# A change to a kernel

A Trainium2 kernel in Tile for eight cores. Each change is traced through the code before it is run; then its result is given, and at the end why.

## The inputs

From the reference program:

~~~python
kernel_name = 'mk_flamingo_gated_d1_seqx_r4_aeed24'
~~~

The reference program's inputs, by name, type and shape, before any split over the cores:

~~~text
x: bfloat16 [16, 256, 256]
ctx_1024: bfloat16 [16, 256, 256]
g_xattn: bfloat16 [1]
g_ffn: bfloat16 [1]
L0_xattn_w_q: bfloat16 [256, 256]
L0_xattn_b_q: bfloat16 [256]
L0_xattn_w_k: bfloat16 [256, 256]
L0_xattn_b_k: bfloat16 [256]
L0_xattn_w_v: bfloat16 [256, 256]
L0_xattn_b_v: bfloat16 [256]
L0_xattn_w_o: bfloat16 [256, 256]
L0_xattn_b_o: bfloat16 [256]
L0_ffn_conf_w: bfloat16 [8, 256]
L0_ffn_conf_b: bfloat16 [8]
L0_ffn_gate_w: bfloat16 [8, 1024, 256]
L0_ffn_up_w: bfloat16 [8, 1024, 256]
L0_ffn_down_w: bfloat16 [8, 256, 1024]
L0_ffn_wealth: bfloat16 [8]
~~~

## The kernel

This version passes the check below.

~~~python
import concourse.bass as bass
import concourse.tile as tile
from concourse import mybir
BF = mybir.dt.bfloat16
F32 = mybir.dt.float32
I32 = mybir.dt.int32
U32 = mybir.dt.uint32
ALU = mybir.AluOpType
ACTF = mybir.ActivationFunctionType
AX = mybir.AxisListType
PSUM = bass.MemoryType.PSUM
GROUPS = [list(range(8))]
ALL8 = ("core_a", "core_b", "hbm")
def input_shard_spec():
    return {
        "x": (ALL8, None, None),
        "ctx_1024": (ALL8, None, None),
        "L0_ffn_gate_w": (None, ALL8, None),
        "L0_ffn_up_w": (None, ALL8, None),
        "L0_ffn_down_w": (None, None, ALL8),
    }
def kernel(tc, ins, outs):
    nc = tc.nc
    from contextlib import ExitStack
    with ExitStack() as es:
        sb = es.enter_context(tc.tile_pool(name="sb", bufs=1))
        wk = es.enter_context(tc.tile_pool(name="wk", bufs=2))
        es1 = es.enter_context(ExitStack())
        p1 = es1.enter_context(tc.tile_pool(name="p1", bufs=1))
        def row(ap):
            return ap.rearrange("(o n) -> o n", o=1)
        x_sb = sb.tile([128, 4, 256], BF, name="x_sb")
        ctx_sb = p1.tile([128, 4, 256], BF, name="ctx_sb")
        nc.sync.dma_start(out=x_sb[:], in_=ins["x"][:].rearrange("b (t p) d -> p (b t) d", p=128))
        nc.scalar.dma_start(out=ctx_sb[:], in_=ins["ctx_1024"][:].rearrange("b (t p) d -> p (b t) d", p=128))
        wnat = {}
        for i, n in enumerate(("q", "k", "v", "o")):
            wnat[n] = p1.tile([128, 2, 256], BF, name=f"wnat_{n}")
            eng = nc.sync if i % 2 == 0 else nc.scalar
            eng.dma_start(out=wnat[n][:], in_=ins[f"L0_xattn_w_{n}"][:].rearrange("(o p) d -> p o d", p=128))
        brow = {}
        for n in ("q", "k"):
            brow[n] = sb.tile([1, 16, 32], BF, name=f"brow_{n}")
            nc.vector.memset(brow[n][:], 0.0)
            if n == "k":
                nc.vector.memset(brow[n][:, :, 16:17], 1.0)
            nc.sync.dma_start(out=brow[n][:, :, 0:16], in_=row(ins[f"L0_xattn_b_{n}"][:]).rearrange("o (h d) -> o h d", d=16))
        for n in ("v", "o"):
            brow[n] = sb.tile([1, 256], BF, name=f"brow_{n}")
            nc.sync.dma_start(out=brow[n][:], in_=row(ins[f"L0_xattn_b_{n}"][:]))
        gate_sb = p1.tile([128, 8, 256], BF, name="gate_sb")
        up_sb = p1.tile([128, 8, 256], BF, name="up_sb")
        down_sb = p1.tile([128, 8, 2, 128], BF, name="down_sb")
        nc.sync.dma_start(out=gate_sb[:], in_=ins["L0_ffn_gate_w"][:].rearrange("e p d -> p e d"))
        nc.scalar.dma_start(out=up_sb[:], in_=ins["L0_ffn_up_w"][:].rearrange("e p d -> p e d"))
        nc.sync.dma_start(out=down_sb[:], in_=ins["L0_ffn_down_w"][:].rearrange("e (o p) i -> p e o i", p=128))
        misc = sb.tile([1, 32], BF, name="misc")
        nc.sync.dma_start(out=misc[:, 0:1], in_=row(ins["g_xattn"][:]))
        nc.sync.dma_start(out=misc[:, 1:2], in_=row(ins["g_ffn"][:]))
        nc.sync.dma_start(out=misc[:, 8:16], in_=row(ins["L0_ffn_conf_b"][:]))
        nc.sync.dma_start(out=misc[:, 16:24], in_=row(ins["L0_ffn_wealth"][:]))
        conf_sb = sb.tile([8, 256], BF, name="conf_sb")
        nc.sync.dma_start(out=conf_sb[:], in_=ins["L0_ffn_conf_w"][:])
        identf = sb.tile([128, 128], F32, name="identf")
        ident = sb.tile([128, 128], BF, name="ident")
        nc.gpsimd.memset(identf[:], 0.0)
        nc.gpsimd.affine_select(out=identf[:], in_=identf[:], compare_op=ALU.not_equal, fill=1.0, base=0, pattern=[[-1, 128]], channel_multiplier=1)
        nc.vector.tensor_copy(out=ident[:], in_=identf[:])
        ones = sb.tile([1, 256], BF, name="ones")
        nc.vector.memset(ones[:], 1.0)
        onesf = sb.tile([1, 128], F32, name="onesf")
        nc.vector.memset(onesf[:], 1.0)
        miscf = sb.tile([1, 32], F32, name="miscf")
        nc.vector.tensor_copy(out=miscf[:, 0:2], in_=misc[:, 0:2])
        nc.vector.tensor_copy(out=miscf[:, 8:24], in_=misc[:, 8:24])
        mhalf = sb.tile([128, 1], F32, name="mhalf")
        nc.vector.memset(mhalf[:], -0.5)
        iota8 = sb.tile([128, 8], F32, name="iota8")
        nc.gpsimd.iota(iota8[:], pattern=[[1, 8]], base=0, channel_multiplier=0, allow_small_or_imprecise_dtypes=True)
        all_w = [sb.tile([128, 8, 1536], BF, name=f"all_w{k}") for k in range(4)]
        with tc.tile_pool(name="ps1", bufs=1, space=PSUM) as ps:
            def pE():
                return ps.tile([128, 1024], F32, name="pE", tag="E", bufs=2)
            def pM(shape=(128, 512), dt=F32):
                return ps.tile(list(shape), dt, name="pM", tag="M", bufs=2)
            def pA(shape, dt=F32):
                return ps.tile(list(shape), dt, name="pA", tag="A", bufs=1)
            def pT(shape, dt=BF):
                return ps.tile(list(shape), dt, name="pT", tag="T", bufs=1)
            wT = {}
            for n in ("q", "k", "v", "o"):
                pt = pM((128, 2, 256), BF)
                for ib in range(2):
                    for ob in range(2):
                        nc.tensor.transpose(pt[:, ib, ob * 128:(ob + 1) * 128], wnat[n][:, ob, ib * 128:(ib + 1) * 128], ident[:])
                if n in ("q", "k"):
                    wT[n] = sb.tile([128, 2, 16, 32], BF, name=f"wT_{n}")
                    nc.gpsimd.memset(wT[n][:], 0.0)
                    nc.vector.tensor_copy(out=wT[n][:, :, :, 0:16], in_=pt[:].rearrange("p i (h d) -> p i h d", d=16))
                else:
                    wT[n] = sb.tile([128, 2, 256], BF, name=f"wT_{n}")
                    nc.vector.tensor_copy(out=wT[n][:], in_=pt[:])
            gps = pT((128, 2), F32)
            nc.tensor.matmul(gps[:], lhsT=onesf[:], rhs=miscf[:, 0:2], start=True, stop=True)
            tg = sb.tile([128, 2], F32, name="tg")
            nc.scalar.activation(out=tg[:], in_=gps[:], func=ACTF.Tanh)
            def layernorm(src_tile, t, dst):
                st = wk.tile([128, 6], F32, name="ln_st", tag="ln_st")
                mv = wk.tile([128, 2], F32, name="ln_mv", tag="ln_mv")
                rs = wk.tile([128, 1], F32, name="ln_rs", tag="ln_rs")
                nc.vector.bn_stats(out=st[:], in_=src_tile[:, t, :])
                nc.vector.bn_aggr(out=mv[:], in_=st[:])
                nc.vector.tensor_scalar(rs[:], mv[:, 1:2], 1e-5, None, ALU.add)
                nc.gpsimd.tensor_tensor(out=rs[:], in0=rs[:], in1=mhalf[:], op=ALU.pow)
                nc.vector.tensor_scalar(dst, src_tile[:, t, :], mv[:, 0:1], rs[:], ALU.subtract, ALU.mult)
            xn = sb.tile([128, 4, 256], BF, name="xn")
            xnT, ctxT, qp, kp, va = [], [], [], [], []
            for b in range(2):
                pt = pM((128, 2, 256), BF)
                for qt in range(2):
                    layernorm(x_sb, 2 * b + qt, xn[:, 2 * b + qt, :])
                    for ib in range(2):
                        nc.tensor.transpose(pt[:, ib, qt * 128:(qt + 1) * 128], xn[:, 2 * b + qt, ib * 128:(ib + 1) * 128], ident[:])
                xt = p1.tile([128, 2, 256], BF, name=f"xnT{b}")
                nc.scalar.copy(out=xt[:], in_=pt[:])
                pt = pM((128, 2, 256), BF)
                for qt in range(2):
                    for ib in range(2):
                        nc.tensor.transpose(pt[:, ib, qt * 128:(qt + 1) * 128], ctx_sb[:, 2 * b + qt, ib * 128:(ib + 1) * 128], ident[:])
                ct = p1.tile([128, 2, 256], BF, name=f"ctxT{b}")
                nc.vector.tensor_copy(out=ct[:], in_=pt[:])
                def proj(n, src):
                    pe = pE()
                    for g in range(4):
                        o = pe[:, g * 256:(g + 1) * 256]
                        for ib in range(2):
                            nc.tensor.matmul(o, lhsT=wT[n][:, ib, g * 4:(g + 1) * 4, :].rearrange("p h d -> p (h d)"), rhs=src[:, ib, :], start=(ib == 0), stop=False)
                        nc.tensor.matmul(o, lhsT=brow[n][:, g * 4:(g + 1) * 4, :].rearrange("p h d -> p (h d)"), rhs=ones[:], start=False, stop=True)
                    return pe
                pe = proj("q", xt)
                q = p1.tile([128, 4, 256], BF, name=f"qp{b}")
                nc.scalar.activation(out=q[:].rearrange("p g n -> p (g n)"), in_=pe[:], func=ACTF.Copy, scale=0.25)
                pe = proj("k", ct)
                k = p1.tile([128, 4, 256], BF, name=f"kp{b}")
                nc.vector.tensor_copy(out=k[:].rearrange("p g n -> p (g n)"), in_=pe[:])
                v = p1.tile([128, 2, 16, 17], BF, name=f"va{b}")
                nc.gpsimd.memset(v[:, :, :, 16:17], 1.0)
                pv = pM((128, 2, 256))
                for kt in range(2):
                    for ib in range(2):
                        nc.tensor.matmul(pv[:, kt, :], lhsT=ct[:, ib, kt * 128:(kt + 1) * 128], rhs=wT["v"][:, ib, :], start=(ib == 0), stop=False)
                    nc.tensor.matmul(pv[:, kt, :], lhsT=ones[:, 0:128], rhs=brow["v"][:], start=False, stop=True)
                nc.scalar.copy(out=v[:, :, :, 0:16], in_=pv[:].rearrange("p t (h d) -> p t h d", d=16))
                xnT.append(xt); ctxT.append(ct); qp.append(q); kp.append(k); va.append(v)
            my_w = [p1.tile([128, 1536], BF, name=f"my_w{k}") for k in range(4)]
            for e in range(8):
                pt = pM((128, 768), BF)
                for ib in range(2):
                    nc.tensor.transpose(pt[:, ib * 128:(ib + 1) * 128], gate_sb[:, e, ib * 128:(ib + 1) * 128], ident[:])
                    nc.tensor.transpose(pt[:, 256 + ib * 128:256 + (ib + 1) * 128], up_sb[:, e, ib * 128:(ib + 1) * 128], ident[:])
                    nc.tensor.transpose(pt[:, 512 + ib * 128:512 + (ib + 1) * 128], down_sb[:, e, ib, :], ident[:])
                nc.vector.tensor_copy(out=my_w[e // 2][:, (e % 2) * 768:(e % 2 + 1) * 768], in_=pt[:])
            with tc.collective(replica_groups=GROUPS, shared_outs=[w[:] for w in all_w], sems=4) as cc:
                for k in range(4):
                    inc = cc.remote_dma_broadcast_einops(all_w[k][:], my_w[k][:], remote_sem=cc.sems[k], repeat="R p f -> S p R f")
                    cc.wait_inc(cc.sems[k], inc, acquire=[all_w[k][:]])
            x1 = sb.tile([128, 4, 256], F32, name="x1")
            for b in range(2):
                mpad = p1.tile([128, 2, 16, 32], BF, name=f"mpad{b}")
                nc.gpsimd.memset(mpad[:], 0.0)
                att = p1.tile([128, 2, 256], BF, name=f"att{b}")
                for g in range(4):
                    for j in range(4):
                        h = g * 4 + j
                        pm = pM((128, 2, 256))
                        r = slice(32 * j, 32 * j + 32)
                        for qt in range(2):
                            nc.tensor.matmul(pm[:, qt, :], lhsT=qp[b][r, g, qt * 128:(qt + 1) * 128], rhs=kp[b][r, g, :], start=True, stop=True)
                        nc.vector.tensor_reduce(out=mpad[:, :, h, 16:17].rearrange("p t o -> p (t o)"), in_=pm[:], axis=AX.X, op=ALU.max, negate=True)
                    mt = pT((128, 256))
                    for qt in range(2):
                        nc.tensor.transpose(mt[:, qt * 128:(qt + 1) * 128], mpad[:, qt, g * 4:(g + 1) * 4, :].rearrange("p h d -> p (h d)"), ident[:])
                    qa = wk.tile([128, 256], BF, name="qa", tag="qa")
                    nc.vector.tensor_tensor(out=qa[:], in0=mt[:], in1=qp[b][:, g, :], op=ALU.add)
                    pa = pA((128, 2, 4, 17))
                    for jp in range(2):
                        pe = pE()
                        pev = pe[:].rearrange("p (j k q) -> p j k q", j=2, k=2)
                        for jj in range(2):
                            r = slice(32 * (2 * jp + jj), 32 * (2 * jp + jj) + 32)
                            for kb in range(2):
                                nc.tensor.matmul(pev[:, jj, kb, :], lhsT=kp[b][r, g, kb * 128:(kb + 1) * 128], rhs=qa[r, :], start=True, stop=True)
                        pt_ = wk.tile([128, 2, 2, 256], BF, name="pexp", tag="pexp", bufs=3)
                        nc.scalar.activation(out=pt_[:].rearrange("p j k q -> p (j k q)"), in_=pe[:], func=ACTF.Exp)
                        for jj in range(2):
                            j = 2 * jp + jj
                            for qt in range(2):
                                for kb in range(2):
                                    nc.tensor.matmul(pa[:, qt, j, :], lhsT=pt_[:, jj, kb, qt * 128:(qt + 1) * 128], rhs=va[b][:, kb, g * 4 + j, :], start=(kb == 0), stop=(kb == 1))
                    rc = wk.tile([128, 2, 4, 1], F32, name="rc", tag="rc")
                    nc.vector.reciprocal(out=rc[:], in_=pa[:, :, :, 16:17])
                    for qt in range(2):
                        nc.vector.tensor_tensor(
                            out=att[:, qt, g * 64:(g + 1) * 64].rearrange("p (h d) -> p h d", d=16),
                            in0=pa[:, qt, :, 0:16], in1=rc[:, qt].to_broadcast([128, 4, 16]), op=ALU.mult)
                pt = pM((128, 2, 256), BF)
                for qt in range(2):
                    for ib in range(2):
                        nc.tensor.transpose(pt[:, ib, qt * 128:(qt + 1) * 128], att[:, qt, ib * 128:(ib + 1) * 128], ident[:])
                aT = wk.tile([128, 2, 256], BF, name="aT", tag="aT")
                nc.scalar.copy(out=aT[:], in_=pt[:])
                po = pM((128, 2, 256))
                for qt in range(2):
                    for ib in range(2):
                        nc.tensor.matmul(po[:, qt, :], lhsT=aT[:, ib, qt * 128:(qt + 1) * 128], rhs=wT["o"][:, ib, :], start=(ib == 0), stop=False)
                    nc.tensor.matmul(po[:, qt, :], lhsT=ones[:, 0:128], rhs=brow["o"][:], start=False, stop=True)
                nc.vector.scalar_tensor_tensor(out=x1[:, 2 * b:2 * b + 2, :], in0=po[:], scalar=tg[:, 0:1], in1=x_sb[:, 2 * b:2 * b + 2, :], op0=ALU.mult, op1=ALU.add)
            xf = sb.tile([128, 4, 256], F32, name="xf")
            xTf = sb.tile([128, 2, 512], F32, name="xTf")
            xTb = sb.tile([128, 2, 512], BF, name="xTb")
            for t in range(4):
                layernorm(x1, t, xf[:, t, :])
                pt = pM((128, 2, 128))
                for ib in range(2):
                    nc.tensor.transpose(pt[:, ib, :], xf[:, t, ib * 128:(ib + 1) * 128], identf[:])
                nc.vector.tensor_copy(out=xTf[:, :, t * 128:(t + 1) * 128], in_=pt[:])
                nc.scalar.copy(out=xTb[:, :, t * 128:(t + 1) * 128], in_=pt[:])
            conf_f = sb.tile([8, 256], F32, name="conf_f")
            nc.vector.tensor_copy(out=conf_f[:], in_=conf_sb[:])
            pc = pT((128, 2, 8), F32)
            for ib in range(2):
                nc.tensor.transpose(pc[:, ib, :], conf_f[:, ib * 128:(ib + 1) * 128], identf[0:8, 0:8])
            confT = sb.tile([128, 2, 8], F32, name="confT")
            nc.vector.tensor_copy(out=confT[:], in_=pc[:])
            pw = pT((128, 8), F32)
            nc.tensor.matmul(pw[:], lhsT=onesf[:], rhs=miscf[:, 16:24], start=True, stop=True)
            wealth = sb.tile([128, 8], F32, name="wealth")
            nc.vector.tensor_copy(out=wealth[:], in_=pw[:])
            pl = pA((128, 4, 8))
            for t in range(4):
                for ib in range(2):
                    nc.tensor.matmul(pl[:, t, :], lhsT=xTf[:, ib, t * 128:(t + 1) * 128], rhs=confT[:, ib, :], start=(ib == 0), stop=False)
                nc.tensor.matmul(pl[:, t, :], lhsT=onesf[:], rhs=miscf[:, 8:16], start=False, stop=True)
            bids = sb.tile([128, 4, 8], F32, name="bids")
            nc.scalar.activation(out=bids[:], in_=pl[:], func=ACTF.Tanh, scale=0.5)
            nc.vector.tensor_scalar(bids[:], bids[:], 0.5, 0.5, ALU.mult, ALU.add)
            for t in range(4):
                nc.vector.tensor_tensor(out=bids[:, t, :], in0=bids[:, t, :], in1=wealth[:], op=ALU.mult)
            top = sb.tile([128, 4, 8], F32, name="top")
            idx = sb.tile([128, 4, 8], U32, name="idx")
            for t in range(4):
                nc.vector.max(out=top[:, t, :], in_=bids[:, t, :])
                nc.vector.max_index(out=idx[:, t, :], in_max=top[:, t, :], in_values=bids[:, t, :])
            idxf = sb.tile([128, 4, 2], F32, name="idxf")
            nc.vector.tensor_copy(out=idxf[:], in_=idx[:, :, 0:2])
            dw = sb.tile([128, 4, 1], F32, name="dw")
            w12 = sb.tile([128, 4, 2], F32, name="w12")
            nc.vector.tensor_tensor(out=dw[:], in0=top[:, :, 1:2], in1=top[:, :, 0:1], op=ALU.subtract)
            nc.scalar.activation(out=dw[:], in_=dw[:], func=ACTF.Exp)
            nc.vector.tensor_scalar(w12[:, :, 0:1], dw[:], 1.0, None, ALU.add)
            nc.vector.reciprocal(out=w12[:, :, 0:1], in_=w12[:, :, 0:1])
            nc.vector.tensor_tensor(out=w12[:, :, 1:2], in0=dw[:], in1=w12[:, :, 0:1], op=ALU.mult)
            nc.vector.tensor_scalar(w12[:], w12[:], tg[:, 1:2], None, ALU.mult)
            comb = sb.tile([128, 4, 8], F32, name="comb")
            tmp8 = sb.tile([128, 4, 8], F32, name="tmp8")
            for t in range(4):
                nc.vector.tensor_scalar(comb[:, t, :], iota8[:], idxf[:, t, 0:1], w12[:, t, 0:1], ALU.is_equal, ALU.mult)
                nc.vector.tensor_scalar(tmp8[:, t, :], iota8[:], idxf[:, t, 1:2], w12[:, t, 1:2], ALU.is_equal, ALU.mult)
            nc.vector.tensor_tensor(out=comb[:], in0=comb[:], in1=tmp8[:], op=ALU.add)
            pcT = pM((8, 512))
            for t in range(4):
                nc.tensor.transpose(pcT[:, t * 128:(t + 1) * 128], comb[:, t, :], identf[:])
            combT = sb.tile([8, 512], BF, name="combT")
            nc.vector.tensor_copy(out=combT[:], in_=pcT[:])
            sel8 = sb.tile([8, 8, 128], BF, name="sel8")
            for e in range(8):
                nc.vector.tensor_copy(out=sel8[:, e, :], in_=ident[0:8, e:e + 1].to_broadcast([8, 128]))
        es1.close()
        p2 = es.enter_context(tc.tile_pool(name="p2", bufs=1, reuse_waits="tile"))
        with tc.tile_pool(name="ps2", bufs=1, space=PSUM, reuse_waits="tile") as ps:
            yT = ps.tile([128, 2, 512], F32, name="yT", tag="y", bufs=1)
            for e in range(8):
                k, eo = e // 2, (e % 2) * 768
                pwb = ps.tile([128, 512], F32, name="pwb", tag="o", bufs=1)
                nc.tensor.matmul(pwb[:], lhsT=sel8[:, e, :], rhs=combT[:], start=True, stop=True)
                wb = wk.tile([128, 512], BF, name="wb", tag="wb")
                nc.scalar.copy(out=wb[:], in_=pwb[:])
                for r in range(8):
                    pg = ps.tile([128, 512], F32, name="pg", tag="g", bufs=2)
                    pu = ps.tile([128, 512], F32, name="pu", tag="u", bufs=2)
                    for ib in range(2):
                        nc.tensor.matmul(pg[:], lhsT=all_w[k][:, r, eo + ib * 128:eo + (ib + 1) * 128], rhs=xTb[:, ib, :], start=(ib == 0), stop=(ib == 1))
                    for ib in range(2):
                        nc.tensor.matmul(pu[:], lhsT=all_w[k][:, r, eo + 256 + ib * 128:eo + 256 + (ib + 1) * 128], rhs=xTb[:, ib, :], start=(ib == 0), stop=(ib == 1))
                    sg = wk.tile([128, 512], BF, name="sg", tag="sg", bufs=3)
                    nc.scalar.activation(out=sg[:], in_=pg[:], func=ACTF.Silu)
                    hw = wk.tile([128, 512], BF, name="hw", tag="hw", bufs=3)
                    nc.vector.tensor_tensor(out=hw[:], in0=pu[:], in1=sg[:], op=ALU.mult)
                    h2 = wk.tile([128, 512], BF, name="h2", tag="h2", bufs=3)
                    nc.vector.tensor_tensor(out=h2[:], in0=hw[:], in1=wb[:], op=ALU.mult)
                    for ob in range(2):
                        nc.tensor.matmul(yT[:, ob, :], lhsT=all_w[k][:, r, eo + 512 + ob * 128:eo + 512 + (ob + 1) * 128], rhs=h2[:], start=(e == 0 and r == 0), stop=(e == 7 and r == 7))
            ysb = p2.tile([128, 2, 512], F32, name="ysb")
            nc.vector.tensor_copy(out=ysb[:], in_=yT[:])
            res = p2.tile([128, 4, 256], BF, name="res")
            for t in range(4):
                po = ps.tile([128, 256], F32, name="po", tag="g", bufs=2)
                for ob in range(2):
                    nc.tensor.transpose(po[:, ob * 128:(ob + 1) * 128], ysb[:, ob, t * 128:(t + 1) * 128], identf[:])
                nc.vector.tensor_tensor(out=res[:, t, :], in0=po[:], in1=x1[:, t, :], op=ALU.add)
            every = p2.tile([128, 8, 1024], BF, name="every")
            with tc.collective(replica_groups=GROUPS, shared_outs=[every[:]], sems=1) as cc:
                inc = cc.remote_dma_broadcast_einops(every[:], res[:].rearrange("p t d -> p (t d)"), remote_sem=cc.sems[0], repeat="R p f -> S p R f")
                cc.wait_inc(cc.sems[0], inc, acquire=[every[:]])
            ov = outs[0][:].rearrange("(r b) (t p) d -> p r (b t) d", r=8, p=128)
            for r in range(8):
                eng = nc.sync if r % 2 == 0 else nc.scalar
                eng.dma_start(out=ov[:, r], in_=every[:, r, :].rearrange("p (t d) -> p t d", d=256))
~~~

## The check

Each version is built for the chip and then run in the instruction-level simulator with its race detector on. The run must end, and the outputs must be finite and agree with the reference within bounds. A version can fail by a data race, a semaphore race, a deadlock, NaN or inf, wrong values, a read of memory that it has not written, or a refusal by the build. The simulator fills memory that was never written with NaN and refuses most reads of bytes that still belong to an earlier tile. Tile gives a tile its slot at its first write; tiles of one tag take their slots in the order in which the code first writes them, while other ready work may be reordered; a deadlock over slots is found when the kernel is built. The race detector takes semaphore waits and drains, with what follows from them, as order. Queue order serves between TensorE's matmuls and transposes, except in the row-tile case below; on another engine it does not order a compute instruction's write after an earlier compute instruction's read, whatever the distance. It also counts as data races, when nothing orders them, two engines on one PSUM bank and 32-partition quadrant, reads included; two matmuls from different row tiles of one tiling mode into one bank and quadrant; and two Pool instructions in which different Q7 cores both read or both write the same 16 partitions, the cores being counted from each operand's start partition. A wait on an engine's compute instruction covers its earlier compute instructions. Most reads of SBUF or PSUM bytes last written under another tensor's name are refused, padding included.

## Change 1, to the kernel above

~~~diff
--- before.py
+++ after.py
@@ -1,8 +1,10 @@
 import concourse.bass as bass
 import concourse.tile as tile
-from concourse import mybir
+from concourse import dve_ops, mybir
 BF = mybir.dt.bfloat16
 F32 = mybir.dt.float32
+F16 = mybir.dt.float16
+ENGS = [mybir.EngineType.PE, mybir.EngineType.Activation, mybir.EngineType.DVE]
 I32 = mybir.dt.int32
 U32 = mybir.dt.uint32
 ALU = mybir.AluOpType
@@ -75,8 +77,14 @@
         nc.vector.tensor_copy(out=miscf[:, 8:24], in_=misc[:, 8:24])
         mhalf = sb.tile([128, 1], F32, name="mhalf")
         nc.vector.memset(mhalf[:], -0.5)
-        iota8 = sb.tile([128, 8], F32, name="iota8")
-        nc.gpsimd.iota(iota8[:], pattern=[[1, 8]], base=0, channel_multiplier=0, allow_small_or_imprecise_dtypes=True)
+        iota8 = sb.tile([128, 4, 2, 8], F32, name="iota8")
+        nc.gpsimd.iota(iota8[:], pattern=[[0, 4], [0, 2], [1, 8]], base=0, channel_multiplier=0, allow_small_or_imprecise_dtypes=True)
+        slots = sb.tile([128, 1024], F16, name="slots")
+        nc.gpsimd.iota(slots[:], pattern=[[1, 1024]], base=1, channel_multiplier=0, allow_small_or_imprecise_dtypes=True)
+        onesb = sb.tile([128, 128], BF, name="onesb")
+        nc.gpsimd.memset(onesb[:], 1.0)
+        tri = sb.tile([128, 128], BF, name="tri")
+        nc.gpsimd.affine_select(out=tri[:], in_=onesb[:], compare_op=ALU.is_gt, fill=0.0, base=0, pattern=[[1, 128]], channel_multiplier=-1)
         all_w = [sb.tile([128, 8, 1536], BF, name=f"all_w{k}") for k in range(4)]
         with tc.tile_pool(name="ps1", bufs=1, space=PSUM) as ps:
             def pE():
@@ -215,16 +223,16 @@
                         nc.tensor.matmul(po[:, qt, :], lhsT=aT[:, ib, qt * 128:(qt + 1) * 128], rhs=wT["o"][:, ib, :], start=(ib == 0), stop=False)
                     nc.tensor.matmul(po[:, qt, :], lhsT=ones[:, 0:128], rhs=brow["o"][:], start=False, stop=True)
                 nc.vector.scalar_tensor_tensor(out=x1[:, 2 * b:2 * b + 2, :], in0=po[:], scalar=tg[:, 0:1], in1=x_sb[:, 2 * b:2 * b + 2, :], op0=ALU.mult, op1=ALU.add)
-            xf = sb.tile([128, 4, 256], F32, name="xf")
-            xTf = sb.tile([128, 2, 512], F32, name="xTf")
-            xTb = sb.tile([128, 2, 512], BF, name="xTb")
+            xf = p1.tile([128, 4, 256], F32, name="xf")
+            xb = sb.tile([128, 4, 256], BF, name="xb")
+            xTf = p1.tile([128, 2, 512], F32, name="xTf")
             for t in range(4):
                 layernorm(x1, t, xf[:, t, :])
+                nc.scalar.copy(out=xb[:, t, :], in_=xf[:, t, :])
                 pt = pM((128, 2, 128))
                 for ib in range(2):
                     nc.tensor.transpose(pt[:, ib, :], xf[:, t, ib * 128:(ib + 1) * 128], identf[:])
                 nc.vector.tensor_copy(out=xTf[:, :, t * 128:(t + 1) * 128], in_=pt[:])
-                nc.scalar.copy(out=xTb[:, :, t * 128:(t + 1) * 128], in_=pt[:])
             conf_f = sb.tile([8, 256], F32, name="conf_f")
             nc.vector.tensor_copy(out=conf_f[:], in_=conf_sb[:])
             pc = pT((128, 2, 8), F32)
@@ -244,69 +252,154 @@
             bids = sb.tile([128, 4, 8], F32, name="bids")
             nc.scalar.activation(out=bids[:], in_=pl[:], func=ACTF.Tanh, scale=0.5)
             nc.vector.tensor_scalar(bids[:], bids[:], 0.5, 0.5, ALU.mult, ALU.add)
-            for t in range(4):
-                nc.vector.tensor_tensor(out=bids[:, t, :], in0=bids[:, t, :], in1=wealth[:], op=ALU.mult)
+            nc.vector.tensor_tensor(out=bids[:], in0=bids[:], in1=wealth[:].rearrange("p (o e) -> p o e", o=1).to_broadcast([128, 4, 8]), op=ALU.mult)
             top = sb.tile([128, 4, 8], F32, name="top")
             idx = sb.tile([128, 4, 8], U32, name="idx")
             for t in range(4):
                 nc.vector.max(out=top[:, t, :], in_=bids[:, t, :])
                 nc.vector.max_index(out=idx[:, t, :], in_max=top[:, t, :], in_values=bids[:, t, :])
-            idxf = sb.tile([128, 4, 2], F32, name="idxf")
-            nc.vector.tensor_copy(out=idxf[:], in_=idx[:, :, 0:2])
             dw = sb.tile([128, 4, 1], F32, name="dw")
             w12 = sb.tile([128, 4, 2], F32, name="w12")
             nc.vector.tensor_tensor(out=dw[:], in0=top[:, :, 1:2], in1=top[:, :, 0:1], op=ALU.subtract)
             nc.scalar.activation(out=dw[:], in_=dw[:], func=ACTF.Exp)
+            idxf = sb.tile([128, 4, 2, 1], F32, name="idxf")
+            nc.vector.tensor_copy(out=idxf[:], in_=idx[:, :, 0:2].rearrange("p t (k o) -> p t k o", o=1))
+            oh = sb.tile([128, 4, 2, 8], BF, name="oh")
+            nc.vector.tensor_tensor(out=oh[:], in0=iota8[:], in1=idxf[:].to_broadcast([128, 4, 2, 8]), op=ALU.is_equal)
+            sel = sb.tile([128, 4, 8], BF, name="sel")
+            nc.vector.tensor_tensor(out=sel[:], in0=oh[:, :, 0, :], in1=oh[:, :, 1, :], op=ALU.add)
+            before = sb.tile([128, 4, 8], BF, name="before")
+            pre = sb.tile([128, 4, 16], BF, name="pre")
+            to = sb.tile([128, 2, 8], BF, name="to")
+            nc.gpsimd.memset(before[:, 0, :], 0.0)
+            nc.gpsimd.memset(pre[:], 0.0)
+            for t in range(3):
+                nc.vector.tensor_tensor(out=before[:, t + 1, :], in0=before[:, t, :], in1=sel[:, t, :], op=ALU.add)
+            nc.vector.tensor_tensor(out=to[:, 0, :], in0=before[:, 3, :], in1=sel[:, 3, :], op=ALU.add)
+            nc.vector.tensor_tensor(out=pre[:, 0, 8:16], in0=before[:, 3, :], in1=sel[:, 3, :], op=ALU.add)
+            nc.vector.tensor_tensor(out=pre[:, 1, 8:16], in0=pre[:, 0, 7:15], in1=pre[:, 0, 6:14], op=ALU.add)
+            nc.vector.tensor_tensor(out=pre[:, 2, 8:16], in0=pre[:, 1, 8:16], in1=pre[:, 1, 6:14], op=ALU.add)
+            nc.vector.tensor_tensor(out=to[:, 1, :], in0=pre[:, 2, 8:16], in1=pre[:, 2, 4:12], op=ALU.add)
+            pns = pT((128, 16), F32)
+            nc.tensor.matmul(pns[:], lhsT=onesb[:], rhs=to[:].rearrange("p a e -> p (a e)"), start=True, stop=True)
+            prk = pA((128, 4, 8))
+            nc.tensor.matmul(prk[:].rearrange("p t e -> p (t e)"), lhsT=tri[:], rhs=sel[:].rearrange("p t e -> p (t e)"), start=True, stop=False)
+            nc.tensor.matmul(prk[:].rearrange("p t e -> p (t e)"), lhsT=onesb[:], rhs=before[:].rearrange("p t e -> p (t e)"), start=False, stop=True)
+            ns = sb.tile([128, 16], I32, name="ns")
+            nc.vector.tensor_scalar(ns[:, 0:8], pns[:, 0:8], 1.0, None, ALU.max)
+            nc.vector.tensor_copy(out=ns[:, 8:16], in_=pns[:, 8:16])
+            rk = sb.tile([128, 4, 8], F32, name="rk")
+            nc.vector.scalar_tensor_tensor(out=rk[:], in0=prk[:], scalar=1.0, in1=sel[:], op0=ALU.add, op1=ALU.mult)
+            base = sb.tile([128, 1, 8], F32, name="base")
+            nc.vector.tensor_copy(out=base[:, 0, :], in_=pns[:, 8:16])
+            place = sb.tile([128, 4, 1, 8], F32, name="place")
+            nc.vector.tensor_tensor(out=place[:, :, 0, :], in0=rk[:], in1=base[:].to_broadcast([128, 4, 8]), op=ALU.add)
+            prod = sb.tile([128, 4, 2, 8], F32, name="prod")
+            pos = sb.tile([128, 4, 2], F32, name="pos")
+            nc.vector.tensor_tensor(out=prod[:], in0=oh[:], in1=place[:].to_broadcast([128, 4, 2, 8]), op=ALU.mult)
+            nc.vector.tensor_reduce(out=pos[:], in_=prod[:], axis=AX.X, op=ALU.add)
             nc.vector.tensor_scalar(w12[:, :, 0:1], dw[:], 1.0, None, ALU.add)
             nc.vector.reciprocal(out=w12[:, :, 0:1], in_=w12[:, :, 0:1])
             nc.vector.tensor_tensor(out=w12[:, :, 1:2], in0=dw[:], in1=w12[:, :, 0:1], op=ALU.mult)
             nc.vector.tensor_scalar(w12[:], w12[:], tg[:, 1:2], None, ALU.mult)
-            comb = sb.tile([128, 4, 8], F32, name="comb")
-            tmp8 = sb.tile([128, 4, 8], F32, name="tmp8")
-            for t in range(4):
-                nc.vector.tensor_scalar(comb[:, t, :], iota8[:], idxf[:, t, 0:1], w12[:, t, 0:1], ALU.is_equal, ALU.mult)
-                nc.vector.tensor_scalar(tmp8[:, t, :], iota8[:], idxf[:, t, 1:2], w12[:, t, 1:2], ALU.is_equal, ALU.mult)
-            nc.vector.tensor_tensor(out=comb[:], in0=comb[:], in1=tmp8[:], op=ALU.add)
-            pcT = pM((8, 512))
-            for t in range(4):
-                nc.tensor.transpose(pcT[:, t * 128:(t + 1) * 128], comb[:, t, :], identf[:])
-            combT = sb.tile([8, 512], BF, name="combT")
-            nc.vector.tensor_copy(out=combT[:], in_=pcT[:])
-            sel8 = sb.tile([8, 8, 128], BF, name="sel8")
-            for e in range(8):
-                nc.vector.tensor_copy(out=sel8[:, e, :], in_=ident[0:8, e:e + 1].to_broadcast([8, 128]))
         es1.close()
         p2 = es.enter_context(tc.tile_pool(name="p2", bufs=1, reuse_waits="tile"))
+        w2 = es.enter_context(tc.tile_pool(name="w2", bufs=2, reuse_waits="tile"))
+        why = "counts of 512 tokens, clamped to 1 or more, and their prefix sums"
+        vals = []
+        for i in range(4):
+            lim = (1, 512) if i < 2 else (0, 1024)
+            vals += nc.values_load_multi_w_load_instructions(ns[0:1, 4 * i:4 * i + 4], engines=ENGS, min_val=lim[0], max_val=lim[1], skip_runtime_bounds_check_because=why)[1]
+        num, off = vals[:8], vals[8:]
+        regs = {}
+        for eng in (nc.tensor, nc.scalar, nc.vector):
+            regs[eng] = [eng.shape_register(e) for e in range(8)]
+            for e in range(8):
+                eng.move_shape([regs[eng][e]], [[(1, num[e])]])
         with tc.tile_pool(name="ps2", bufs=1, space=PSUM, reuse_waits="tile") as ps:
-            yT = ps.tile([128, 2, 512], F32, name="yT", tag="y", bufs=1)
+            ya = p2.tile([128, 1536], BF, name="ya")
+            yb = p2.tile([128, 1536], BF, name="yb")
+            picks, xgs = {}, {}
+            def shaped(ap, eng, e):
+                return ap.shape_from_register(regs[eng][e])
+            def mark(e):
+                picks[e] = w2.tile([128, 4, 512], BF, name="picks", tag="picks")
+                for t in range(4):
+                    nc.vector.tensor_scalar(shaped(picks[e][:, t, :], nc.vector, e), shaped(slots[:, 0:512], nc.vector, e), rk[:, t, e:e + 1], None, ALU.is_equal)
+            def gather(e):
+                px = ps.tile([128, 2, 512], F32, name="px", tag="s", bufs=1)
+                for t in range(4):
+                    for ib in range(2):
+                        nc.tensor.matmul(shaped(px[:, ib, :], nc.tensor, e), lhsT=xb[:, t, ib * 128:(ib + 1) * 128], rhs=shaped(picks[e][:, t, :], nc.tensor, e), start=(t == 0), stop=(t == 3))
+                xgs[e] = w2.tile([128, 2, 512], BF, name="xg", tag="xg")
+                nc.scalar.activation(out=shaped(xgs[e][:, 0, :], nc.scalar, e), in_=shaped(px[:, 0, :], nc.scalar, e), func=ACTF.Copy)
+                nc.vector.tensor_copy(out=shaped(xgs[e][:, 1, :], nc.vector, e), in_=shaped(px[:, 1, :], nc.vector, e))
+            wsel = p2.tile([128, 4, 1024], BF, name="wsel")
+            wselT = p2.tile([128, 8, 512], BF, name="wselT")
+            def weigh(t):
+                half = w2.tile([128, 2, 1024], BF, name="half", tag="half", bufs=1)
+                for k in range(2):
+                    nc.vector.tensor_scalar(half[:, k, :], slots[:], pos[:, t, k:k + 1], w12[:, t, k:k + 1], ALU.is_equal, ALU.mult)
+                nc.vector.tensor_tensor(out=wsel[:, t, :], in0=half[:, 0, :], in1=half[:, 1, :], op=ALU.add)
+            def turn(c):
+                pt = ps.tile([128, 512], BF, name="pwT", tag="s", bufs=1)
+                for t in range(4):
+                    nc.tensor.transpose(pt[:, t * 128:(t + 1) * 128], wsel[:, t, c * 128:(c + 1) * 128], ident[:])
+                nc.scalar.copy(out=wselT[:, c, :], in_=pt[:])
+            yps = ps.tile([128, 2, 512], F32, name="yps", tag="y", bufs=1)
+            for ob in range(2):
+                nc.vector.memset(yps[:, ob, :], 0.0)
+            mark(0)
+            gather(0)
+            pend = []
+            def down(e, r, h):
+                k, eo = e // 2, (e % 2) * 768
+                for ob in range(2):
+                    nc.tensor.matmul(shaped(yps[:, ob, :], nc.tensor, e), lhsT=all_w[k][:, r, eo + 512 + ob * 128:eo + 512 + (ob + 1) * 128], rhs=shaped(h[:], nc.tensor, e), start=(r == 0), stop=(r == 7))
+                if r == 7:
+                    nc.scalar.copy(out=ya[:, bass.ds(off[e], 512)], in_=yps[:, 0, :])
+                    nc.vector.tensor_copy(out=yb[:, bass.ds(off[e], 512)], in_=yps[:, 1, :])
             for e in range(8):
                 k, eo = e // 2, (e % 2) * 768
-                pwb = ps.tile([128, 512], F32, name="pwb", tag="o", bufs=1)
-                nc.tensor.matmul(pwb[:], lhsT=sel8[:, e, :], rhs=combT[:], start=True, stop=True)
-                wb = wk.tile([128, 512], BF, name="wb", tag="wb")
-                nc.scalar.copy(out=wb[:], in_=pwb[:])
                 for r in range(8):
                     pg = ps.tile([128, 512], F32, name="pg", tag="g", bufs=2)
                     pu = ps.tile([128, 512], F32, name="pu", tag="u", bufs=2)
                     for ib in range(2):
-                        nc.tensor.matmul(pg[:], lhsT=all_w[k][:, r, eo + ib * 128:eo + (ib + 1) * 128], rhs=xTb[:, ib, :], start=(ib == 0), stop=(ib == 1))
-                    for ib in range(2):
-                        nc.tensor.matmul(pu[:], lhsT=all_w[k][:, r, eo + 256 + ib * 128:eo + 256 + (ib + 1) * 128], rhs=xTb[:, ib, :], start=(ib == 0), stop=(ib == 1))
-                    sg = wk.tile([128, 512], BF, name="sg", tag="sg", bufs=3)
-                    nc.scalar.activation(out=sg[:], in_=pg[:], func=ACTF.Silu)
-                    hw = wk.tile([128, 512], BF, name="hw", tag="hw", bufs=3)
-                    nc.vector.tensor_tensor(out=hw[:], in0=pu[:], in1=sg[:], op=ALU.mult)
-                    h2 = wk.tile([128, 512], BF, name="h2", tag="h2", bufs=3)
-                    nc.vector.tensor_tensor(out=h2[:], in0=hw[:], in1=wb[:], op=ALU.mult)
-                    for ob in range(2):
-                        nc.tensor.matmul(yT[:, ob, :], lhsT=all_w[k][:, r, eo + 512 + ob * 128:eo + 512 + (ob + 1) * 128], rhs=h2[:], start=(e == 0 and r == 0), stop=(e == 7 and r == 7))
-            ysb = p2.tile([128, 2, 512], F32, name="ysb")
-            nc.vector.tensor_copy(out=ysb[:], in_=yT[:])
+                        nc.tensor.matmul(shaped(pg[:], nc.tensor, e), lhsT=all_w[k][:, r, eo + ib * 128:eo + (ib + 1) * 128], rhs=shaped(xgs[e][:, ib, :], nc.tensor, e), start=(ib == 0), stop=(ib == 1))
+                    for ib in range(2):
+                        nc.tensor.matmul(shaped(pu[:], nc.tensor, e), lhsT=all_w[k][:, r, eo + 256 + ib * 128:eo + 256 + (ib + 1) * 128], rhs=shaped(xgs[e][:, ib, :], nc.tensor, e), start=(ib == 0), stop=(ib == 1))
+                    sg = w2.tile([128, 512], BF, name="sg", tag="sg", bufs=3)
+                    nc.scalar.activation(out=shaped(sg[:], nc.scalar, e), in_=shaped(pg[:], nc.scalar, e), func=ACTF.Silu)
+                    h = w2.tile([128, 512], BF, name="h", tag="h", bufs=4)
+                    nc.vector.custom_op(dve_ops.TENSOR_MUL_SAT, out=shaped(h[:], nc.vector, e), in0=shaped(pu[:], nc.vector, e), in1=shaped(sg[:], nc.vector, e), s0=3e38, s1=-3e38)
+                    pend.append((e, r, h))
+                    if len(pend) > 2:
+                        down(*pend.pop(0))
+                    if r == 3 and e < 7:
+                        mark(e + 1)
+                    if r == 5 and e < 7:
+                        gather(e + 1)
+                if e < 4:
+                    weigh(e)
+                else:
+                    turn(2 * e - 8)
+                    turn(2 * e - 7)
+            while pend:
+                down(*pend.pop(0))
+            yn = p2.tile([128, 8, 2, 128], BF, name="yn")
+            for c in range(8):
+                pt = ps.tile([128, 2, 128], BF, name="pyn", tag="gu"[c % 2], bufs=2)
+                for ob, y in enumerate((ya, yb)):
+                    nc.tensor.transpose(pt[:, ob, :], y[:, c * 128:(c + 1) * 128], ident[:])
+                if c % 2:
+                    nc.scalar.copy(out=yn[:, c], in_=pt[:])
+                else:
+                    nc.vector.tensor_copy(out=yn[:, c], in_=pt[:])
             res = p2.tile([128, 4, 256], BF, name="res")
             for t in range(4):
-                po = ps.tile([128, 256], F32, name="po", tag="g", bufs=2)
-                for ob in range(2):
-                    nc.tensor.transpose(po[:, ob * 128:(ob + 1) * 128], ysb[:, ob, t * 128:(t + 1) * 128], identf[:])
+                po = ps.tile([128, 256], F32, name="po", tag="gu"[t % 2], bufs=2)
+                for c in range(8):
+                    nc.tensor.matmul(po[:], lhsT=wselT[:, c, t * 128:(t + 1) * 128], rhs=yn[:, c].rearrange("p o d -> p (o d)"), start=(c == 0), stop=(c == 7))
                 nc.vector.tensor_tensor(out=res[:, t, :], in0=po[:], in1=x1[:, t, :], op=ALU.add)
             every = p2.tile([128, 8, 1024], BF, name="every")
             with tc.collective(replica_groups=GROUPS, shared_outs=[every[:]], sems=1) as cc:
~~~

### Trace

1. Hunks in order.
 - Header: adds `dve_ops`, `F16`, and `ENGS` (PE, Activation, DVE).
 - Constants: `iota8` grows to [128,4,2,8]. New `slots` (F16, 1..1024), `onesb`, `tri`.
 - Norm: `xf` and `xTf` move to `p1`. `xb` (BF, token-major) replaces `xTb`.
 - Routing: one-hot `oh`, `sel`, `before`, `pre`, `to`; PSUM `pns` (tag T) and `prk` (tag A); `ns` (I32), `rk`, `base`, `place`, `pos`. `comb`, `combT` and `sel8` go.
 - Pools and registers: `w2`; 16 loaded values, 8 shape registers on each of three engines.
 - Expert phase: `mark`, `gather`, `weigh`, `turn`, delayed `down`, PSUM tags s, y, g, u; `ya`/`yb` at a runtime offset.
 - Tail: `yn` transposes, then `po` as eight accumulating matmuls.

2. `tri`: the `affine_select` expression is j - p, kept where it is > 0. With `lhsT=tri`, output row j sums rows p < j, an exclusive rank. `before[:, t]` holds the per-partition counts of tiles 0..t-1, and `onesb` sums them over partitions. `prk` is thus the number of earlier tokens of that expert. First matmul `start=True`, second `start=False`, same columns and bank: it accumulates.

3. Prefix sums, with c[e] at `pre[:,0,8+e]`. Row 1 at 8+e is c[e-1]+c[e-2]. Row 2 is c[e-1]..c[e-4], as `pre[:, 1, 6:14]` reads the memset zeros at 6 and 7. `to[:,1,e]` adds `pre[:, 2, 4:12]`, whose 4..7 are zero, giving c[e-1]..c[e-8]. For e=7 it is c[0..6]; for e=0 it is 0. The values are at most 8 per partition, exact in BF. `pns` is at most 1024, exact in F32 and in I32.

4. Who writes `before[:,0]` and the rest of `pre`? Two Pool memsets of different tiles, both starting at partition 0, so each core keeps its own partitions. The later DVE writes overlap the `pre` memset and get a tracked dependency. Unwritten bytes: `before` rows 1..3 are written by the three adds, and both halves of `to` and of `ns` are written.

5. Positions. `rk` = (rank+1)*sel, and 0 where unselected. `slots[:,0:512]` is 1..512, so 0 never matches and rank n matches column n. `place` = rk + base; the product with `oh` and the reduction give base+rank+1 for each of the two picks. Against `slots` 1..1024 this names column base+rank. F16 holds integers to 2048 exactly. Each token picks two distinct indices, so one expert has at most 512 tokens and the total is 1024. Broadcast shapes agree: [128,4,2,1], [128,4,1,8] and [128,1,8] each widen only unit dims.

6. Operand legality. `pns` and `prk` are read by DVE, one PSUM tensor each, with `sel` in SBUF. `shaped(pu)` is PSUM with `sg` in SBUF: one PSUM input. PSUM writes by DVE are the F32 memsets of `yps`. No Pool instruction names PSUM. All new DVE inputs start at partition 0, so the quadrant rule stays quiet.

7. Does a shaped access leave unwritten columns that something reads? With n = num[e]: `picks` n columns written, n read by the matmul; `px` n written, n read; `xg`, `pg`, `pu`, `sg`, `h` likewise, all under register e. The only full-width read is `in_=yps[:, 0, :]` and its twin. Both banks were first filled by `nc.vector.memset(yps[:, ob, :], 0.0)`, so columns beyond n hold zeros or an earlier expert's finite sums. This closes.

8. Empty expert: count 0 becomes n=1. No `rk` equals slot 1, so `picks` is zero there and the result column is zero. It is stored at off[e], which equals off[e+1], and the next expert overwrites it. For e=7, off=1024 and nothing below 1024 is touched.

9. `ya` store: 512 wide at off[e]. e=0 covers 0..511. A middle e starts at most 512 after its predecessor, so no gap. e=7 starts at 1024-c7 ≥ 512 and reaches ≥ 1024. The end is at most 1024+512 = 1536, the tile width. Stale tails are overwritten by the next expert only if stores run in expert order: `ya` stores are all ScalarE, `yb` all DVE, and each later store waits for matmuls that had to wait for the earlier read of `yps`. The order holds through PE.

10. `down` delay: `pend` holds (0,0),(0,1),(0,2), then pops (0,0). `h` has 4 slots and at most three are outstanding, so slot 4 is free. At the end of e=0, (0,6) and (0,7) are pending and run during e=1, r=0 and 1, using `num[0]` and `off[0]` through their own `e`. `start=(r == 0)` clears only the bank of that `ob`. Expert 1's first down matmul into each bank comes after the copy of that bank, by write-after-read. The last two are drained by `while pend`.

11. Slots and cycles. `xgs[e+1]` is first written in `gather` at r=5, reusing `xgs[e-1]`, whose readers all precede in PE order. `picks` has the same pattern. Tag s with one slot: `px`(5) at e=4, then `turn(0)`, `turn(1)`, then `px`(6); each is evacuated by ACT or DVE from work already ready. `half` is consumed inside `weigh`. No cycle.

12. PSUM banks in `ps2`: s 2, y 2, g 2, u 2, total 8. `px[:,0]` goes to ACT and `px[:,1]` to DVE, different banks; `yps` is split the same way. In `ps1`: E 4, M 2, A 1, T 1, still 8.

13. SBUF. `sb` is about 125,900 B (98,304 in `all_w`), `wk` about 9,470, `p1` 59,520: about 194,900. Second phase: `p2` 6,144+16,384+4,096+2,048+16,384 = 45,056; `w2` 8,192+4,096+4,096+3,072+4,096 = 23,552; total about 204,000 against about 212,800. Margin near 9,000 B, above the closeness threshold.

14. Tail. `turn` covers c = 0..7 over e = 4..7, after `weigh` 0..3. `wselT[:, c, t*128..]` is [slot, token] and `yn[:, c]` is [slot, 256], so `po` is [token, 256] summed over eight c. `yn` flattens as (o d), matching x1. The BF transposes write even contiguous runs. The pick weight moves to after the down product; the roundings stay BF with F32 sums.

15. Register side. Bounds (1,512) and (0,1024) match steps 3 and 8. The value list splits as `vals[:8]`, `vals[8:]`, matching `ns`. The load reads `ns` only after both writes. How the builder keeps `move_shape` ahead of the shaped instructions is not printed, nor is the definition of `TENSOR_MUL_SAT`; read as a product limited to ±3e38, it gives the old value. The Trainium skill does not say either.

16. Weighing: no printed line leaves a gap. The riskiest access is the full read of `yps` after partial shaped writes, with the overlapping store at `off[e]`; it is closed by the two memsets and by expert order through `yps`. The remaining risk lies in register-shaped instructions and the custom op. The forecast is a pass.

Verdict before the run: it passes the check (chance of passing: 79 in 100).

### Result

The version passed the check.

## Why change 1 passed

A near version read memory that it had not written, or went out of bounds:

~~~text
concourse.bass_interp.WorkerFailure: Worker process crashed during simulation: 1 (exit code 1), 2 (exit code 1), 3 (exit code 1), 5 (exit code 1), 7 (exit code 1), 8 (exit code 1)
Worker 1 raised RuntimeError: Attempt to read data for psum tensor py_1228 (id: 109) accessed memory that's potentially conflicting with
- zero_1178 (line 350, id: 101)
(The other workers' errors are in this exception's `raised`, and on stderr.)
~~~

From that version to this one:

~~~diff
--- before.py
+++ after.py
@@ -347,20 +347,17 @@
                     nc.tensor.transpose(pt[:, t * 128:(t + 1) * 128], wsel[:, t, c * 128:(c + 1) * 128], ident[:])
                 nc.scalar.copy(out=wselT[:, c, :], in_=pt[:])
+            yps = ps.tile([128, 2, 512], F32, name="yps", tag="y", bufs=1)
             for ob in range(2):
-                zero = ps.tile([128, 2, 512], F32, name="zero", tag="y", bufs=1) if ob == 0 else zero
-                nc.vector.memset(zero[:, ob, :], 0.0)
+                nc.vector.memset(yps[:, ob, :], 0.0)
             mark(0)
             gather(0)
             pend = []
-            py = {}
             def down(e, r, h):
                 k, eo = e // 2, (e % 2) * 768
-                if r == 0:
-                    py[e] = ps.tile([128, 2, 512], F32, name="py", tag="y", bufs=1)
                 for ob in range(2):
-                    nc.tensor.matmul(shaped(py[e][:, ob, :], nc.tensor, e), lhsT=all_w[k][:, r, eo + 512 + ob * 128:eo + 512 + (ob + 1) * 128], rhs=shaped(h[:], nc.tensor, e), start=(r == 0), stop=(r == 7))
+                    nc.tensor.matmul(shaped(yps[:, ob, :], nc.tensor, e), lhsT=all_w[k][:, r, eo + 512 + ob * 128:eo + 512 + (ob + 1) * 128], rhs=shaped(h[:], nc.tensor, e), start=(r == 0), stop=(r == 7))
                 if r == 7:
-                    nc.scalar.copy(out=ya[:, bass.ds(off[e], 512)], in_=py[e][:, 0, :])
-                    nc.vector.tensor_copy(out=yb[:, bass.ds(off[e], 512)], in_=py[e][:, 1, :])
+                    nc.scalar.copy(out=ya[:, bass.ds(off[e], 512)], in_=yps[:, 0, :])
+                    nc.vector.tensor_copy(out=yb[:, bass.ds(off[e], 512)], in_=yps[:, 1, :])
             for e in range(8):
                 k, eo = e // 2, (e % 2) * 768
~~~

The easiest place to break is the full-width evacuation. `down` writes only the first num[e] columns of each bank through `shaped(yps[:, ob, :], nc.tensor, e)`, yet `in_=yps[:, 0, :]` and `in_=yps[:, 1, :]` read all 512. Columns past the count hold bytes that no matmul of that expert wrote. They are legal to read because `nc.vector.memset(yps[:, ob, :], 0.0)` filled both banks under the same tensor name, and `yps` is one tile used for all eight experts.

The near version did the same memset on a tile `zero` of tag y and then took a fresh `py[e]` in that slot for each expert. The bytes were finite, but those beyond the count still belonged to `zero`. The message says this: a read of `py_1228` met memory of `zero_1178`. The read is likely one of the two copies at r == 7, since they are the only reads of `py[e]` in the printed lines. The deciding rule, from the check's text and the message, is that most reads of bytes last written under another tensor's name are refused.

Later experts find zeros or an earlier expert's finite sums there. The next store at the next offset covers that tail, or it lies at column 1024 or beyond, which `yn` does not read.

On a chip. No chip run of this version is shown, and a pass in the simulator leaves that open.

The trace in hindsight. The forecast was right, and step 7 decided it: it asked which access is wider than the count and closed it with the two memsets under the name `yps`. Step 16 named that same access as the riskiest.

Step 9 holds when recounted: the store of e=7 starts in 512..1024 and ends in 1024..1536.

Step 15 rested on unprinted lines, the ordering of `move_shape` and the meaning of `TENSOR_MUL_SAT`; the pass settles both for the simulator. Step 13's sums were rounded, and the build's acceptance settles that they fit.

To carry over. When a matmul's width comes from a runtime count but its PSUM tile is read at full width, check that the remaining columns were written earlier under that same tile's name, not under another tile of its tag.
